# Graph aggregation, recurrent cell, causal attention and expert layers over 1354 rows

A Trainium2 kernel in raw Bass, and a series of changes to it. Each change is traced through the code, then its result is given.

The kernel handles 1354 rows as 11 tiles of 128, gathered into three groups that are 512, 512 and 384 columns wide. Each engine runs its own program: the PE multiplies and transposes into eight PSUM banks, ACT copies results out and applies table functions, the DVE does elementwise work and reductions, Pool supplies powers and constants, and the sync engine moves data. For attention, the PE stacks high and low parts of q and k through banks, ACT copies the stacks into `QS` and `KS`, and one list, `schedule`, drives the score maxima, key steps and value sums on the PE, ACT and DVE. Buffers and banks are reused throughout, and counting semaphores such as `s_st3`, `s_stack`, `s_vc` and `s_mxr` order each reuse.

## The inputs

The reference program's inputs, by name, type and shape:

~~~text
x: float32 [1354, 128]
adj: float32 [1354, 1354]
L0_gnn_W: float32 [128, 128]
L0_ffn_ln_w: float32 [128]
L0_ffn_ln_b: float32 [128]
L0_ffn_W: float32 [128, 128]
L0_ffn_b: float32 [128]
L1_gnn_W: float32 [128, 128]
L1_gnn_b: float32 [128]
L1_ffn_ln1_w: float32 [128]
L1_ffn_ln2_w: float32 [128]
L1_ffn_wq: float32 [128, 128]
L1_ffn_wk: float32 [64, 128]
L1_ffn_wv: float32 [64, 128]
L1_ffn_wo: float32 [128, 128]
L1_ffn_router_w: float32 [8, 128]
L1_ffn_w1: float32 [8, 341, 128]
L1_ffn_w2: float32 [8, 128, 341]
L1_ffn_w3: float32 [8, 341, 128]
L2_gnn_W: float32 [128]
L2_ffn_router_w1: float32 [128, 64]
L2_ffn_router_b1: float32 [64]
L2_ffn_router_w2: float32 [64, 6]
L2_ffn_router_b2: float32 [6]
L2_ffn_expert_w1: float32 [6, 128, 128]
L2_ffn_expert_b1: float32 [6, 128]
L2_ffn_expert_w2: float32 [6, 128, 128]
L2_ffn_expert_b2: float32 [6, 128]
L2_ffn_expert_w3: float32 [6, 128, 128]
L2_ffn_expert_b3: float32 [6, 128]
L3_gnn_W: float32 [128, 128]
L3_ffn_Wr: float32 [128, 8]
L3_ffn_br: float32 [8]
L3_ffn_W1: float32 [8, 128, 128]
L3_ffn_b1: float32 [8, 128]
L3_ffn_g1: float32 [8, 128]
L3_ffn_be1: float32 [8, 128]
L3_ffn_m1: float32 [8, 128]
L3_ffn_v1: float32 [8, 128]
L3_ffn_W2: float32 [8, 128, 128]
L3_ffn_b2: float32 [8, 128]
L3_ffn_g2: float32 [8, 128]
L3_ffn_be2: float32 [8, 128]
L3_ffn_m2: float32 [8, 128]
L3_ffn_v2: float32 [8, 128]
L3_ffn_Wo: float32 [8, 128, 128]
L3_ffn_bo: float32 [8, 128]
~~~

## The kernel

This version passes the check below. Parts that the changes do not touch are left out, as marked.

~~~python
from contextlib import ExitStack
import numpy as np
import concourse.bass as bass
from concourse import mybir
F32 = mybir.dt.float32
F32R = mybir.dt.float32r
ALU = mybir.AluOpType
ACT = mybir.ActivationFunctionType
AX = mybir.AxisListType
P = 128
T = 1354
NT = -(-T // P)
TP = NT * P
GROUPS = [range(4 * g, min(4 * g + 4, NT)) for g in range(-(-NT // 4))]
NG = len(GROUPS)
WIDTH = [P * len(g) for g in GROUPS]
COLS = [slice(512 * g, 512 * g + WIDTH[g]) for g in range(NG)]
FG = [range(3 * g, min(3 * g + 3, NT)) for g in range(-(-NT // 3))]
NF = len(FG)
FCOLS = [slice(P * g[0], P * (g[-1] + 1)) for g in FG]
EPS_LN = 1e-5
ITERS = 30
HID = 3 * P
EPS_RMS = 1e-6
EPS_BN = 1e-3
E1, E2, E3 = 8, 6, 8
MASKED = -1e30
GAIN = 100.0
HEADS, KV_HEADS, HD = 4, 2, 32
def tile(buf, t):
    return buf[:, t * P:(t + 1) * P]
def recurrent_slots(eng, slot):
    end = ITERS * NF
    def fixed(n):
        slot(lambda c: (n + c) % NF, lambda c: n + c + 1, lambda c: 0 <= n + c < end)
# ... lines 36 to 43 left out
    def __init__(self, n, at, expert, pair):
        self.n = n
        self.group = at % NG
        self.slot = at // NG % 2
        self.parity = at % 2
        self.expert = expert
        self.pair = pair
def expert_slots(eng, experts, lag, work, after=None):
    two = 2 * NG
    total = NG * experts
    def fixed(n):
        work(lambda c: Unit(n + c, n + c, (n + c) // NG, (n + c) // two) if 0 <= n + c < total else None)
    for n in range(two):
        fixed(n)
        if after and n in after:
            after[n]()
    with eng.Fori(0, experts // 2 - 2) as i:
# ... lines 61 to 64 left out
def wait_count(eng, semaphore, count):
    if not isinstance(count, int) or count > 0:
        eng.wait_ge(semaphore, count)
def build(nc, d, out, adj_lo_dram):
    ctx = ExitStack()
    with ctx:
        def sb(name, shape, dt=F32):
            return ctx.enter_context(nc.sbuf_tensor(name, shape, dt))
        def sem(name):
            return ctx.enter_context(nc.semaphore(name))
# ... lines 75 to 80 left out
        R = [sb(f"work{i}", [P, TP]) for i in range(5)]
# ... lines 82 to 154 left out
        PS = [ctx.enter_context(nc.psum_tensor(f"bank{b}", [P, 512], F32)) for b in range(8)]
# ... lines 156 to 208 left out
        s_v = sem("v_projected")
        s_vc = sem("v_copied")
        s_qr = sem("q_roped")
        s_qh = sem("q_hi_ready")
# ... lines 213 to 215 left out
        s_kl = sem("k_lo_ready")
        s_stack = sem("qk_stacked")
        s_mx = sem("scores_for_max")
        s_mxr = sem("scores_reduced")
# ... lines 220 to 265 left out
        QS = [adj_lo[:, h, :] for h in range(HEADS)]
        KS = [adj_lo[:, HEADS + v, :] for v in range(KV_HEADS)]
        QH, QL, KHL = (adj_lo[:, HEADS + KV_HEADS + n, :] for n in range(3))
        VA = R[0][:].rearrange("p (t v c) -> p t v c", v=KV_HEADS, c=2 * HD)
        PT = [R[1][:, 0:512], R[1][:, 512:1024], R[2][:, 0:512]]
        RL = R[2][:, 512:1024]
        YT = R[3]
        MT = R[4][:, 0:512].rearrange("p (t h c) -> p t h c", h=HEADS, c=HD)
        HB = [[R[1 + j][:, 512 * b:512 * b + 512] for j in range(3)] for b in range(2)]
        SB = [R[4][:, 512 * b:512 * b + 512] for b in range(2)]
        SMALL2 = [(a_w, "a_w"), (a_ln1, "a_ln1"), (a_ln2, "a_ln2"), (a_wo, "a_wo"), (a_router, "a_router"), (mask_f, "mask"),
                  (k_pad, "k_pad"), (descend, "descend"), (par2, "par2"), (bn, "bn"), (r2_w1, "r2_w1"), (r2_b1, "r2_b1"),
                  (r2_w2, "r2_w2"), (r2_b2, "r2_b2"), (r3_w, "r3_w"), (r3_b, "r3_b"), (b3, "b3")]
        def max_pieces(g, h):
            for t in GROUPS[g]:
                for c in range(g + 1):
                    yield t, 512 * c, (512 if c < g else (t - 4 * g + 1) * P), c
        def key_steps(g):
            for kt in range(GROUPS[g][-1] + 1):
                yield kt, max(0, kt - 4 * g) * P
        def stack_bank(g, n):
            return ((0, 1, 2, 7) if g < 2 else (3, 4, 5, 7))[(6 * (g % 2) + n) % 4]
        def keys_before(g, h):
            return sum(HEADS * len(list(key_steps(b))) for b in range(g)) + h * len(list(key_steps(g)))
        schedule = [("max", 0, h, piece) for h in range(HEADS) for piece in max_pieces(0, h)] + [("rows", 0, 0, None)]
        for g in range(NG):
            for h in range(HEADS):
                ahead = list(max_pieces(g + 1, h)) if g + 1 < NG else []
                steps = list(key_steps(g))
                for n, step in enumerate(steps):
                    schedule.append(("key", g, h, step))
                    take = len(ahead) // (len(steps) - n)
                    schedule += [("max", g + 1, h, piece) for piece in ahead[:take]]
                    ahead = ahead[take:]
# ... lines 300 to 304 left out
        def _(sp):
# ... lines 306 to 325 left out
            def moe_up(e):
                sp.dma_start(w_raw.rearrange("p (a n) -> p a n", a=1), d["moe_w13"][:, bass.ds(e, 1), :]).then_inc(s_raw, 16)
            def moe_down(e, s):
                sp.dma_start(w2[s].rearrange("p (a n) -> p a n", a=1), d["moe_w2"][:, bass.ds(e, 1), :]).then_inc(s_w2[s], 16)
# ... lines 330 to 346 left out
            for n, experts, src in ((0, E2, "l2_w"), (1, E3, "l3_w")):
                sems = s_exp[n]
                loaded = (sems["even_loaded"], sems["odd_loaded"])
                def load(e, s):
                    sp.dma_start(w2[s].rearrange("p (a n) -> p a n", a=1), d[src][:, bass.ds(e, 1), :]).then_inc(loaded[s], 16)
                if n == 0:
                    sp.wait_ge(s_my, NG * E1)
                else:
                    sp.wait_ge(s_exp[0]["product3"], 3 * E2)
                load(0, 0)
# ... lines 357 to 362 left out
        def _(pe):
# ... lines 364 to 379 left out
            def aggregate(q, self_loop):
# ... lines 381 to 389 left out
                for c in range(NG):
                    for k in GROUPS[-1]:
                        last = tile_product(k, c, False, k == NT - 1 and not (self_loop and c == NG - 1))
                    if self_loop and c == NG - 1:
                        for k in GROUPS[-1]:
                            last = self_product(k, stop=k == NT - 1)
# ... lines 396 to 398 left out
            def tile_product(k, c, first, end):
                dst = PS[c][:, 0:WIDTH[c]]
                mm(dst, tile(split_hi, k), adj_hi[:, k, COLS[c]], start=first, stop=False)
                mm(dst, tile(split_hi, k), adj_lo[:, k, COLS[c]], start=False, stop=False)
                return mm(dst, tile(split_lo, k), adj_hi[:, k, COLS[c]], start=False, stop=end)
            def self_product(k, stop=False):
                dst = tile(PS[k // 4], k % 4)
                mm(dst, tile(split_hi, k), ident_r[:], start=False, stop=False)
                return mm(dst, tile(split_lo, k), ident_r[:], start=False, stop=stop)
            def mix(q, w):
                for g in range(NG):
                    pe.wait_ge(s_aggt, NG * q + g + 1)
                    for t in GROUPS[g]:
                        dst = tile(PS[3 + g], t % 4)
                        if w is None:
                            last = nc.tensor.transpose(dst, tile(R[1], t), ident[:])
                        else:
                            last = mm(dst, tile(R[1], t), gnn_w[:, w, :], start=True, stop=True)
                    last.then_inc(s_mix, 1)
            pe.wait_ge(s_small, 8 * 16)
            aggregate(0, True)
            mix(0, 0)
            pe.wait_ge(s_f0_w, 1)
            def slot(place, count, valid):
                if valid(2):
                    g = place(2)
                    pe.wait_ge(s_h2, count(2))
                    for n, t in enumerate(FG[g]):
                        last = nc.tensor.transpose(tile(PS[g], n), tile(R[0], t), ident[:])
                    last.then_inc(s_tr, 1)
                if valid(1):
                    g = place(1)
                    pe.wait_ge(s_ht, count(1))
                    for n, t in enumerate(FG[g]):
                        last = mm(tile(PS[NF + g], n), tile(R[2], t), f0_m[:], start=True, stop=True)
                    last.then_inc(s_p, 1)
            recurrent_slots(pe, slot)
            aggregate(1, True)
            mix(1, 1)
            def transpose_operand(n):
                for g in range(NG):
                    pe.wait_ge(s_tin, NG * n + g + 1)
                    for t in GROUPS[g]:
                        last = nc.tensor.transpose(tile(PS[g], t % 4), tile(R[0], t), ident[:])
                    last.then_inc(s_tt, 1)
            def three(dst, a_hi, a_lo, b_hi, b_lo, start=True, stop=True):
                mm(dst, a_hi, b_hi, start=start, stop=False)
                mm(dst, a_hi, b_lo, start=False, stop=False)
                return mm(dst, a_lo, b_hi, start=False, stop=stop)
            transpose_operand(0)
            pe.wait_ge(s_wlo, 1)
            for g in range(NG):
                pe.wait_ge(s_tlo, NG if g == 1 else g + 1)
                if g == 2:
                    pe.wait_ge(s_kr, 1)
                banks = (0, 1, 2) if g == 1 else (3, 4, 5)
                for n, b in enumerate(banks):
                    w = slice(P * n, P * (n + 1))
                    last = three(PS[b][:, 0:WIDTH[g]], a_whi[:, w], a_wlo[:, w], split_hi[:, COLS[g]], split_lo[:, COLS[g]])
                last.then_inc(s_q, 1)
                if g == 2:
                    pe.wait_ge(s_vc, 1)
                for t in GROUPS[g]:
                    last = three(PS[6 + g % 2][:, (t % 4) * 64:(t % 4 + 1) * 64], tile(split_hi, t), tile(split_lo, t),
                                 a_whi[:, 384:448], a_wlo[:, 384:448])
                last.then_inc(s_v, 1)
            pe.wait_ge(s_selected, 2)
            pe.wait_ge(s_kr, 2)
            pe.wait_ge(s_vc, 2)
            for g in range(NG):
                pe.wait_ge(s_kr, g + 1)
                pe.wait_ge(s_ql, g + 1)
                for n in range(HEADS + KV_HEADS):
                    if n == HEADS:
                        pe.wait_ge(s_kl, g + 1)
                    before = (HEADS + KV_HEADS) * g + n - 4
                    if before >= 0 and not (g == 2 and n < 3):
                        pe.wait_ge(s_stack, before + 1)
                    dst = PS[stack_bank(g, n)][0:96, 0:WIDTH[g]]
                    if n < HEADS:
                        mm(dst, select_q[:, 96 * n:96 * (n + 1)], QH[:, COLS[g]], start=True, stop=False)
                        last = mm(dst, select_q[:, 96 * (HEADS + n):96 * (HEADS + n + 1)], QL[:, COLS[g]], start=False, stop=True)
                    else:
                        last = mm(dst, select_k[:, 96 * (n - HEADS):96 * (n - HEADS + 1)], KHL[:, COLS[g]], start=True, stop=True)
                    last.then_inc(s_st3, 1)
            pe.wait_ge(s_stack, 2 * (HEADS + KV_HEADS))
            n_max = n_key = n_head = 0
            pending = []
            def values(n, g, h, step, first_key, last_key):
                kt, o = step
                pe.wait_ge(s_e, n + 1)
                mm(PS[5 + (g * HEADS + h) % 2][0:2 * HD, o:WIDTH[g]], VA[:, kt, h // 2, :], PT[n % 3][:, 0:WIDTH[g] - o],
                   start=first_key, stop=last_key).then_inc(s_pv, 1)
            for kind, g, h, item in schedule:
                if kind == "max":
                    t, k0, width, c = item
                    if n_max >= 3:
                        pe.wait_ge(s_mxr, n_max - 2)
                    dst = PS[n_max % 3]
                    last = mm(dst[:, 0:width], QS[h][0:96, t * P:(t + 1) * P], KS[h // 2][0:96, k0:k0 + width], start=True, stop=c < g)
                    if c == g:
                        last = mm(dst[:, width - P:width], ident_r[:], mask[:, 0:P], start=False, stop=True)
                    last.then_inc(s_mx, 1)
                    n_max += 1
                elif kind == "rows":
                    if g == 0:
                        pe.wait_ge(s_stack, NG * (HEADS + KV_HEADS))
                    pe.wait_ge(s_m, g + 1)
                    for t in GROUPS[g]:
                        last = nc.tensor.transpose(tile(PS[7], t % 4), R[4][:, (t % 4) * P:(t % 4 + 1) * P], ident[:])
                    last.then_inc(s_mt, 1)
                elif kind == "key":
                    kt, o = item
                    if kt == 0 and h == 0:
                        pe.wait_ge(s_mrow, g + 1)
                        pe.wait_ge(s_vc, NG)
                        pe.wait_ge(s_pads, 1 + KV_HEADS)
                    if n_key >= 2:
                        pe.wait_ge(s_e, n_key - 1)
                    dst = PS[3 + n_key % 2]
                    diagonal = kt >= 4 * g
                    last = mm(dst[:, 0:WIDTH[g] - o], KS[h // 2][:, kt * P:(kt + 1) * P], QS[h][:, 512 * g + o:512 * g + WIDTH[g]],
                              start=True, stop=not diagonal)
                    if diagonal:
                        last = mm(dst[:, 0:P], ident_r[:], mask[:, P:2 * P], start=False, stop=True)
                    last.then_inc(s_sc, 1)
                    if kt == 0 and n_head >= 2:
                        pe.wait_ge(s_yl, n_head - 1)
                    if len(pending) > 0:
                        values(*pending.pop(0))
                    pending.append((n_key, g, h, item, kt == 0, kt == GROUPS[g][-1]))
                    n_key += 1
                else:
                    values(*pending.pop(0))
                    n_head += 1
            for g in range(NG):
                pe.wait_ge(s_y, g + 1)
                if g == 0:
                    pe.wait_ge(s_mxr, n_max)
                for t in GROUPS[g]:
                    last = mm(tile(PS[g], t % 4), tile(YT, t), a_wo[:], start=True, stop=True)
                last.then_inc(s_wo, 1)
            transpose_operand(1)
            pe.wait_ge(s_tlo, 2 * NG)
            for t in range(NT):
                last = three(PS[6][:, t * 8:t * 8 + 8], tile(split_hi, t), tile(split_lo, t), a_rhi[:], a_rlo[:])
            last.then_inc(s_lgp, 1)
            def moe(unit):
                up, down = unit(0), unit(-1)
                if up:
                    s, g = up.slot, up.group
                    if g == 0:
                        pe.wait_ge(s_mlo, up.expert + 1)
                    for j in range(3):
                        wait_count(pe, s_mh, up.n * 3 + (j - 1))
                        for b in (0, 2):
                            w = slice(HID * (b // 2) + P * j, HID * (b // 2) + P * (j + 1))
                            last = three(PS[b + (up.parity + j) % 2][:, 0:WIDTH[g]], w_hi[s][:, w], w_lo[s][:, w], split_hi[:, COLS[g]], split_lo[:, COLS[g]])
                        last.then_inc(s_mp, 1)
                if down:
                    s, g = down.slot, down.group
                    if g == 0:
                        pe.wait_ge(s_w2[s], down.pair * 16 + 16)
                    pe.wait_ge(s_mh, down.n * 3 + 3)
                    wait_count(pe, s_ma, down.n - 1)
                    for t in GROUPS[g]:
                        for j in range(3):
                            last = mm(tile(PS[4 + down.parity], t % 4), tile(HB[down.parity][j], t % 4), w2[s][:, j * P:(j + 1) * P],
                                      start=j == 0, stop=j == 2)
                    last.then_inc(s_my, 1)
            expert_slots(pe, E1, 1, moe)
# ... lines 570 to 588 left out
                def after_slot(m):
                    if m >= 3:
                        product(m - 3)
                    if m <= 4:
                        transposed(m - 2)
# ... lines 594 to 637 left out
        def _(act):
            order = [0]
            def link(ins):
                order[0] += 1
                ins.then_inc(s_act, 1)
                act.wait_ge(s_act, order[0])
            for k in range(NT):
                act.wait_ge(s_adj[k % 4], 16 * (k // 4 + 1))
                nc.scalar.activation(adj_hi[:, k, :], R[k % 4][:], ACT.Copy).then_inc(s_adj_hi, 1)
            act.wait_ge(s_deg_row, 1)
            for g in range(NG):
                ins = nc.scalar.activation(R[4][0:1, COLS[g]], PS[g][0:1, 0:WIDTH[g]], ACT.Copy)
            ins.then_inc(s_deg_sb, 1)
            def hi_part(n):
                for g in range(NG):
                    act.wait_ge(s_feat, NG * n + g + 1)
                    nc.scalar.activation(split_hi[:, COLS[g]], R[0][:, COLS[g]], ACT.Copy).then_inc(s_hi, 1)
            def copy_aggregate(q):
                for g in range(NG):
                    act.wait_ge(s_agg, NG * q + g + 1)
                    if q == 2:
                        ins = nc.scalar.activation(R[1][:, COLS[g]], PS[g][:, 0:WIDTH[g]], ACT.Identity, scale=l2_scale[:, 0:1])
                    else:
                        ins = nc.scalar.activation(R[1][:, COLS[g]], PS[g][:, 0:WIDTH[g]], ACT.Copy)
                    ins.then_inc(s_aggt, 1)
            hi_part(0)
# ... lines 664 to 669 left out
            act.wait_ge(s_select, 16)
            nc.scalar.activation(select_q, w2_both[:], ACT.Copy).then_inc(s_selected, 1)
            nc.scalar.preload_act_table(ACT.Sigmoid)
            def slot(place, count, valid):
                if valid(3):
                    c = FCOLS[place(3)]
                    act.wait_ge(s_h1, count(3))
                    nc.scalar.activation(R[1][:, c], R[0][:, c], ACT.Sigmoid, scale=1 / GAIN).then_inc(s_sg, 1)
                if valid(4):
                    c = FCOLS[place(4)]
                    act.wait_ge(s_h, count(4))
                    nc.scalar.activation(R[1][:, c], R[0][:, c], ACT.Tanh, scale=1 / GAIN).then_inc(s_t, 1)
                if valid(2):
                    g = place(2)
                    act.wait_ge(s_tr, count(2))
                    nc.scalar.activation(R[2][:, FCOLS[g]], PS[g][:, 0:P * len(FG[g])], ACT.Copy).then_inc(s_ht, 1)
            recurrent_slots(act, slot)
            act.wait_ge(s_select, 32)
            nc.scalar.activation(select_k, w2_both[:, 0:2 * 96], ACT.Copy).then_inc(s_selected, 1)
            hi_part(1)
            copy_aggregate(1)
            for g in range(NG):
                act.wait_ge(s_pre, g + 1)
                nc.scalar.activation(R[2][:, COLS[g]], R[2][:, COLS[g]], ACT.Tanh).then_inc(s_tanh1, 1)
            def squares(n):
                for g in range(NG):
                    if n == 0:
                        act.wait_ge(s_xn, g + 1)
                    else:
                        act.wait_ge(s_x2, g + 1)
                    for t in GROUPS[g]:
                        ins = nc.scalar.activation(tile(R[1], t), tile(xn, t), ACT.Square, accum_out=ssq[:, t:t + 1])
                    ins.then_inc(s_sq3, 1)
            def operand_hi(n):
                for g in range(NG):
                    act.wait_ge(s_tt, NG * n + g + 1)
                    nc.scalar.activation(split_hi[:, COLS[g]], PS[g][:, 0:WIDTH[g]], ACT.Copy).then_inc(s_thi, 1)
            act.wait_ge(s_small2, 16 * len(SMALL2))
            nc.scalar.activation(a_whi[:], a_w[:], ACT.Copy, scale=a_ln1[:, 0:1])
            nc.scalar.activation(a_rhi[:], a_router[:], ACT.Copy, scale=a_ln2[:, 0:1])
            nc.scalar.activation(r2_hi[:], r2_w1[:], ACT.Copy)
            nc.scalar.activation(r3_hi[:], r3_w[:], ACT.Copy).then_inc(s_whi, 1)
            squares(0)
            operand_hi(0)
            def copy_stacks(g):
                w = WIDTH[g]
                for n, dst in enumerate(QS + KS):
                    act.wait_ge(s_st3, (HEADS + KV_HEADS) * g + n + 1)
                    nc.scalar.activation(dst[0:96, COLS[g]], PS[stack_bank(g, n)][0:96, 0:w], ACT.Copy).then_inc(s_stack, 1)
            for g in range(NG):
                act.wait_ge(s_qr, g + 1)
                nc.scalar.activation(QH[:, COLS[g]], R[1][:, COLS[g]], ACT.Copy).then_inc(s_qh, 1)
                act.wait_ge(s_kr, g + 1)
                nc.scalar.activation(KHL[0:64, COLS[g]], R[2][0:64, COLS[g]], ACT.Copy).then_inc(s_kh, 1)
                act.wait_ge(s_v, g + 1)
                n = len(GROUPS[g])
                nc.scalar.activation(VA[:, 4 * g:4 * g + n, :, 0:HD],
                                     PS[6 + g % 2][:, 0:64 * n].rearrange("p (t v c) -> p t v c", v=KV_HEADS, c=HD), ACT.Copy).then_inc(s_vc, 1)
                if g > 1:
                    copy_stacks(g - 2)
            copy_stacks(NG - 2)
            copy_stacks(NG - 1)
            n_key = 0
            finished = None
            def copy_head(g, h):
                act.wait_ge(s_pv, keys_before(g, h) + len(list(key_steps(g))))
                if h == 0 and g > 0:
                    act.wait_ge(s_y, g)
                bank = PS[5 + (g * HEADS + h) % 2]
                nc.scalar.activation(YT[HD * h:HD * (h + 1), COLS[g]], bank[0:HD, 0:WIDTH[g]], ACT.Copy)
                nc.scalar.activation(RL[HD * h:HD * (h + 1), 0:WIDTH[g]], bank[HD:2 * HD, 0:WIDTH[g]], ACT.Copy).then_inc(s_yl, 1)
            for kind, g, h, item in schedule:
                if kind == "head":
                    finished = (g, h)
                elif kind == "rows":
                    act.wait_ge(s_mt, g + 1)
                    for hh in range(HEADS):
                        ins = nc.scalar.activation(QS[hh][96:128, COLS[g]], PS[7][HD * hh:HD * (hh + 1), 0:WIDTH[g]], ACT.Copy)
                    ins.then_inc(s_mrow, 1)
                elif kind == "key":
                    kt, o = item
                    act.wait_ge(s_sc, n_key + 1)
                    if n_key >= 3:
                        act.wait_ge(s_pv, n_key - 2)
                    nc.scalar.activation(PT[n_key % 3][:, 0:WIDTH[g] - o], PS[3 + n_key % 2][:, 0:WIDTH[g] - o], ACT.Exp,
                                         scale=float(HD) ** -0.5).then_inc(s_e, 1)
                    n_key += 1
                    if kt == 1 and finished:
                        copy_head(*finished)
                        finished = None
            copy_head(*finished)
            squares(1)
            operand_hi(1)
            def router_exp(n):
                act.wait_ge(s_lg, n + 1)
                nc.scalar.activation(probs[:], lg[:], ACT.Exp).then_inc(s_ex, 1)
            def split_moe(s, count):
                act.wait_ge(s_raw, count)
                nc.scalar.activation(w_hi[s][:], w_raw, ACT.Copy, scale=a_ln2[:, 0:1]).then_inc(s_mhi, 1)
            def moe(unit):
                up = unit(0)
                if not up:
                    return
                w = WIDTH[up.group]
                for j in range(3):
                    b = (up.parity + j) % 2
                    act.wait_ge(s_mp, up.n * 3 + (j + 1))
                    nc.scalar.activation(SB[b][:, 0:w], PS[b][:, 0:w], ACT.Silu).then_inc(s_ms, 1)
                if up.group == 1 and unit(NG):
                    split_moe(1 - up.slot, up.expert * 16 + 32)
            split_moe(0, 16)
            router_exp(0)
            nc.scalar.preload_act_table(ACT.Silu)
# ... lines 783 to 785 left out
            def expert_layer(n, experts, after):
                sems = s_exp[n]
                def hidden(layer, u):
                    act.wait_ge(sems[f"product{layer}"], u.n + 1)
                    w = WIDTH[u.group]
                    nc.scalar.activation(HB[u.parity][layer - 1][:, 0:w], PS[2 * (layer - 1) + u.parity][:, 0:w], ACT.Relu,
                                         scale=pcol[u.slot][:, 2 * layer - 2:2 * layer - 1],
                                         bias=pcol[u.slot][:, 2 * layer - 1:2 * layer]).then_inc(sems[f"hidden{layer}"], 1)
                def work(unit):
                    one, two, ahead = unit(0), unit(-1), unit(NG)
                    if one:
                        hidden(1, one)
                    if two:
                        hidden(2, two)
                    if one and one.group == 1 and ahead:
                        split_expert(n, ahead.slot, ahead.pair * 16 + 16)
                expert_slots(act, experts, 1, work, after)
            def split_expert(n, s, count):
                sems = s_exp[n]
                act.wait_ge(sems["odd_loaded" if s else "even_loaded"], count)
                nc.scalar.activation(w_hi[s][:, 0:P], w2[s][:, 0:P], ACT.Copy).then_inc(sems["w1_hi"], 1)
            def transposed_weights(n, experts):
                def copy(g):
                    act.wait_ge(s_wt, NG * n + g + 1)
                    nc.scalar.activation(R[3][0:experts, COLS[g]], PS[7][0:experts, 0:WIDTH[g]], ACT.Copy).then_inc(s_wtc, 1)
                return {2 + g: (lambda g=g: copy(g)) for g in range(NG)}
            operand_hi(2)
# ... lines 813 to 817 left out
            def second_exp():
                act.wait_ge(s_m2, 1)
                nc.scalar.activation(rt[:, 5, :], rt[:, 4, :], ACT.Exp).then_inc(s_e2, 1)
# ... lines 821 to 828 left out
        def _(pool):
            order = [0]
            def link(ins):
                order[0] += 1
                ins.then_inc(s_pool, 1)
                pool.wait_ge(s_pool, order[0])
# ... lines 835 to 839 left out
            def rstd(n, scale=None):
                for g in range(NG):
# ... lines 842 to 847 left out
                    link(nc.gpsimd.tensor_tensor(rs[:, c], rs[:, c], power[:, c], ALU.pow))
                    if scale is dinv and g == 0:
                        pool.wait_ge(s_deg, 1)
                        nc.gpsimd.tensor_tensor(dinv[:], deg1[:], power[:], ALU.pow).then_inc(s_dinv, 1)
                        pool.wait_ge(s_dinv, 1)
                    if isinstance(scale, float):
                        ins = nc.gpsimd.tensor_scalar(rss[:, c], rs[:, c], scale, None, ALU.mult)
                    else:
                        ins = nc.gpsimd.tensor_tensor(rss[:, c], rs[:, c], scale[:, c], ALU.mult)
                    ins.then_inc(s_rstd, 1)
# ... lines 858 to 879 left out
            def rms(n):
                for g in range(NG):
                    c = slice(GROUPS[g][0], GROUPS[g][-1] + 1)
                    pool.wait_ge(s_sq3, NG * n + g + 1)
                    link(nc.gpsimd.tensor_scalar(ssq[:, c], ssq[:, c], 1 / P, EPS_RMS, ALU.mult, ALU.add))
                    nc.gpsimd.tensor_tensor(rnorm[:, c], ssq[:, c], power[:, c], ALU.pow).then_inc(s_rms, 1)
            rstd(3)
            rms(0)
            pool.wait_ge(s_tt, NG)
            nc.gpsimd.memset(VA[:, :, :, HD:2 * HD], 1.0).then_inc(s_pads, 1)
            pool.wait_ge(s_pads, 1)
            pool.wait_ge(s_small2, 16 * len(SMALL2))
            pool.wait_ge(s_adj_out, 16)
            for v in range(KV_HEADS):
                nc.gpsimd.tensor_scalar(KS[v][96:128, :], ones[96:128, 0:1].to_broadcast([32, TP]), k_pad[96:128, 0:1], None,
                                        ALU.mult).then_inc(s_pads, 1)
                pool.wait_ge(s_pads, v + 2)
            pool.wait_ge(s_small2, 16 * len(SMALL2))
            for v in (3, 8):
                link(nc.gpsimd.tensor_scalar(bn[:, v, :], bn[:, v, :], EPS_BN, None, ALU.add))
# ... lines 900 to 906 left out
        def _(dve):
            order = [0]
            def link(ins):
                order[0] += 1
                ins.then_inc(s_dve, 1)
                dve.wait_ge(s_dve, order[0])
            def adj_tile(k):
                dve.wait_ge(s_adj_hi, k + 1)
                nc.vector.tensor_tensor(adj_lo[:, k, :], R[k % 4][:], adj_hi[:, k, :].bitcast(F32), ALU.subtract).then_inc(s_adj_lo, 1)
# ... lines 916 to 923 left out
            def normalise(dst, n, ready, groups=GROUPS):
                for group in groups:
                    dve.wait_ge(s_rstd, NG * n + group[-1] // 4 + 1)
                    for t in group:
                        ins = nc.vector.tensor_scalar(tile(dst, t), tile(x, t), mv[:, t, 0:1], rss[:, t:t + 1], ALU.subtract, ALU.mult)
                    ins.then_inc(ready, 1)
            def lo_part(n):
                for g in range(NG):
                    dve.wait_ge(s_hi, NG * n + g + 1)
                    nc.vector.tensor_tensor(split_lo[:, COLS[g]], R[0][:, COLS[g]], split_hi[:, COLS[g]].bitcast(F32), ALU.subtract).then_inc(s_lo, 1)
            def operand_lo(n):
                for g in range(NG):
                    dve.wait_ge(s_thi, NG * n + g + 1)
                    nc.vector.tensor_tensor(split_lo[:, COLS[g]], PS[g][:, 0:WIDTH[g]], split_hi[:, COLS[g]].bitcast(F32), ALU.subtract).then_inc(s_tlo, 1)
            def times_rms(n):
                for g in range(NG):
                    dve.wait_ge(s_rms, NG * n + g + 1)
                    for t in GROUPS[g]:
                        ins = nc.vector.tensor_scalar(tile(R[0], t), tile(xn, t), rnorm[:, t:t + 1], None, ALU.mult)
                    ins.then_inc(s_tin, 1)
            def over(small, experts):
                return small.unsqueeze(2).to_broadcast([P, NT, experts])
            def softmax_begin(n, experts, bias):
# ... lines 947 to 949 left out
                if bias is None:
                    link(nc.vector.tensor_copy(l, src))
                else:
                    link(nc.vector.tensor_tensor(l, src, bias[:, 0:experts].unsqueeze(1).to_broadcast([P, NT, experts]), ALU.add))
                link(nc.vector.tensor_reduce(rt[:, 0, :], l, AX.X, ALU.max))
                nc.vector.tensor_tensor(l, l, over(rt[:, 0, :], experts), ALU.subtract).then_inc(s_lg, 1)
            def softmax_end(n, experts):
                p = probs[:, :, 0:experts]
                dve.wait_ge(s_ex, n + 1)
                link(nc.vector.tensor_reduce(rt[:, 0, :], p, AX.X, ALU.add))
                link(nc.vector.reciprocal(rt[:, 1, :], rt[:, 0, :]))
                link(nc.vector.tensor_tensor(p, p, over(rt[:, 1, :], experts), ALU.mult))
            def best(onehot, src, experts, value):
                sc = score[:, :, 0:experts]
                link(nc.vector.tensor_reduce(rt[:, value, :], src, AX.X, ALU.max))
                link(nc.vector.tensor_tensor(sc, src, over(rt[:, value, :], experts), ALU.is_equal))
                link(nc.vector.tensor_tensor(sc, sc, descend[:, 0:experts].unsqueeze(1).to_broadcast([P, NT, experts]), ALU.mult))
                link(nc.vector.tensor_reduce(rt[:, 0, :], sc, AX.X, ALU.max))
                link(nc.vector.tensor_tensor(onehot, sc, over(rt[:, 0, :], experts), ALU.is_equal))
            def top2(experts):
                f, s2, l, p = (b[:, :, 0:experts] for b in (first, second, lg, probs))
                best(f, p, experts, 2)
                link(nc.vector.scalar_tensor_tensor(l, f, -2.0, p, ALU.mult, ALU.add))
                best(s2, l, experts, 3)
            def accumulate(dst_bank, s, g):
                for t in GROUPS[g]:
                    ins = nc.vector.scalar_tensor_tensor(tile(x, t), tile(dst_bank, t % 4), wcol[s][:, t:t + 1], tile(x, t), ALU.mult, ALU.add)
                return ins
            def later_layers():
                dve.wait_ge(s_small2, 16 * len(SMALL2))
                dve.wait_ge(s_whi, 1)
                nc.vector.scalar_tensor_tensor(a_wlo[:], a_w[:], a_ln1[:, 0:1], a_whi[:].bitcast(F32), ALU.mult, ALU.subtract).then_inc(s_wlo, 1)
# ... lines 982 to 991 left out
                for g in range(NG):
                    bq, br, bk = (0, 1, 2) if g == 1 else (3, 4, 5)
                    w, c = WIDTH[g], COLS[g]
                    dve.wait_ge(s_q, g + 1)
# ... lines 996 to 1007 left out
                link(nc.vector.memset(R[4][:, 0:512], 0.0))
                n_max = 0
                finished = None
                def divide(g):
                    dve.wait_ge(s_yl, HEADS * (g + 1))
                    link(nc.vector.reciprocal(RL[:, 0:WIDTH[g]], RL[:, 0:WIDTH[g]]))
                    nc.vector.tensor_tensor(YT[:, COLS[g]], YT[:, COLS[g]], RL[:, 0:WIDTH[g]], ALU.mult).then_inc(s_y, 1)
                for kind, g, h, item in schedule:
                    if kind == "max":
                        t, k0, width, c = item
                        dve.wait_ge(s_mx, n_max + 1)
                        nc.vector.tensor_reduce(mxc[:, t * HEADS + h, c:c + 1], PS[n_max % 3][:, 0:width], AX.X, ALU.max).then_inc(s_mxr, 1)
                        n_max += 1
                    elif kind == "rows":
                        n = len(GROUPS[g]) * HEADS
                        dve.wait_ge(s_mxr, n_max)
                        link(nc.vector.tensor_reduce(m_neg[:, 0:n], mxc[:, 4 * g * HEADS:4 * g * HEADS + n, 0:g + 1], AX.X, ALU.max))
                        link(nc.vector.tensor_scalar(m_hi[:, 0:n], m_neg[:, 0:n], -1.0, None, ALU.mult))
                        if g > 0:
                            dve.wait_ge(s_mt, g)
                        nt = len(GROUPS[g])
                        hi3 = m_hi[:, 0:n].bitcast(F32).rearrange("p (t h) -> p t h", h=HEADS)
                        nc.vector.tensor_copy(MT[:, 0:nt, :, 0], hi3)
# ... lines 1031 to 1034 left out
                    elif h == HEADS - 1:
                        finished = g
                    if finished is not None and (kind == "head" and h == 0 or kind == "max" and c == 0 and t > 4 * g):
                        divide(finished)
                        finished = None
# ... lines 1040 to 1047 left out
                def split_moe(s, count):
                    dve.wait_ge(s_mhi, count)
                    nc.vector.scalar_tensor_tensor(w_lo[s][:], w_raw, a_ln2[:, 0:1], w_hi[s][:].bitcast(F32), ALU.mult, ALU.subtract).then_inc(s_mlo, 1)
                def moe(unit):
                    up, down, ahead = unit(0), unit(-1), unit(NG)
                    if up:
                        w = WIDTH[up.group]
                        for j in range(3):
# ... lines 1056 to 1058 left out
                            nc.vector.tensor_tensor(HB[up.parity][j][:, 0:w], SB[b][:, 0:w], PS[2 + b][:, 0:w], ALU.mult).then_inc(s_mh, 1)
                        if up.group == 1 and ahead:
                            split_moe(ahead.slot, ahead.expert + 1)
                    if down:
# ... lines 1063 to 1090 left out
                def add_bias_term(n):
                    def add(g):
                        dve.wait_ge(s_exp[n]["accumulated"], g + 2)
                        dve.wait_ge(s_b3, NG * n + g + 1)
                        nc.vector.tensor_tensor(x[:, COLS[g]], x[:, COLS[g]], PS[6][:, 0:WIDTH[g]], ALU.add).then_inc(s_badd, 1)
                        dve.wait_ge(s_badd, NG * n + g + 1)
                    return {3 + g: (lambda g=g: add(g)) for g in range(NG)}
                def split_expert(n, par, e, s):
                    sems = s_exp[n]
                    nc.vector.tensor_copy(pcol[s][:].unsqueeze(2), par[:, :, bass.ds(e, 1)])
                    dve.wait_ge(sems["w1_hi"], e + 1)
                    nc.vector.tensor_tensor(w_lo[s][:, 0:P], w2[s][:, 0:P], w_hi[s][:, 0:P].bitcast(F32), ALU.subtract).then_inc(sems["w1_lo"], 1)
                def expert_layer(n, experts, par, after):
                    sems = s_exp[n]
                    def work(unit):
                        one, three_, ahead = unit(0), unit(-2), unit(NG)
                        if one and one.group == 1 and ahead:
                            wait_count(dve, sems["hidden2"], one.n - 1)
                            split_expert(n, par, ahead.expert, ahead.slot)
# ... lines 1110 to 1123 left out
                def best_two():
                    softmax_end(1, E2)
                    top2(E2)
                    nc.vector.tensor_tensor(rt[:, 4, :], rt[:, 3, :], rt[:, 2, :], ALU.subtract).then_inc(s_m2, 1)
# ... lines 1128 to 1158 left out
                def weigh_all():
                    softmax_end(2, E3)
                    nc.vector.tensor_copy(wgt[:], probs[:]).then_inc(s_wgt, 1)
                    dve.wait_ge(s_wgt, 2)
# ... lines 1163 to 1239 left out
        def _(sp):
            sp.wait_ge(s_final, 1)
            full = NT - 1
            sp.dma_start(out[0:full * P, :].rearrange("(t p) c -> p t c", p=P),
                         x[:, 0:full * P].rearrange("p (t c) -> p t c", c=P)).then_inc(s_out, 16)
            sp.dma_start(out[full * P:T, :], x[0:T - full * P, full * P:]).then_inc(s_out, 16)
            sp.wait_ge(s_out, 32)
def kernel(**inputs):
# ... lines 1248 to 1251 left out
    def rep(v):
        return np.broadcast_to(v, (P,) + v.shape)
# ... lines 1254 to 1268 left out
    }
    inv_freq = 1.0 / 10000.0 ** (np.arange(0, HD, 2, dtype=f32) / HD)
    freqs = np.outer(np.arange(TP, dtype=f32), inv_freq).astype(f32)
    emb = np.concatenate([freqs, freqs], axis=-1)
    sign = np.where(np.arange(HD) < HD // 2, -1, 1).astype(f32)[:, None]
    arrays["cos"] = np.tile(np.cos(emb).T, (P // HD, 1)).astype(f32)
    arrays["sin"] = np.tile(np.sin(emb).T * sign, (P // HD, 1)).astype(f32)
    def rotated(w):
        return w.reshape(-1, 2, HD // 2, P)[:, ::-1].reshape(w.shape)
    wq, wk, wv = a["L1_ffn_wq"], a["L1_ffn_wk"], a["L1_ffn_wv"]
    arrays["a_w"] = np.concatenate([wq, rotated(wq), wk, rotated(wk), wv]).T
# ... lines 1280 to 1288 left out
    select_q = np.zeros((P, 2 * HEADS, 96), f32)
    select_k = np.zeros((P, KV_HEADS, 96), f32)
    lane = np.arange(HD)
    for h in range(HEADS):
        select_q[HD * h + lane, h, lane] = 1
        select_q[HD * h + lane, h, HD + lane] = 1
        select_q[HD * h + lane, HEADS + h, 2 * HD + lane] = 1
    for v in range(KV_HEADS):
        for part, first_row in enumerate((0, 64, 0)):
            select_k[first_row + HD * v + lane, v, HD * part + lane] = 1
    arrays["select_q"] = select_q.reshape(P, -1)
    arrays["select_k"] = select_k.reshape(P, -1)
# ... lines 1301 to 1309 left out
    def layers3(w1, w2, w3):
        return np.concatenate([w.transpose(1, 0, 2) for w in (w1, w2, w3)], axis=2)
    def columns(v, n=8):
        full = np.zeros((P, n), f32)
        full[:, :v.shape[0]] = v.T
        return full
# ... lines 1316 to 1340 left out
    for name, v in arrays.items():
        sent[f"in_{name}"] = np.ascontiguousarray(v)
        d[name] = nc.dram_tensor(f"in_{name}", v.shape, F32, kind="ExternalInput").ap()
    out = nc.dram_tensor("out_x", (T, P), F32, kind="ExternalOutput").ap()
    adj_lo_dram = nc.dram_tensor("adj_lo_store", (P, NT, TP), F32).ap()
# ... lines 1346 to 1349 left out
~~~

## The check

Each version is built for the chip and then run in the instruction-level simulator with its race detector on. The run must end, and the outputs must be finite and agree with the reference within bounds. A version can fail by a data race (a PSUM bank conflict among them), a semaphore race, a deadlock, NaN or inf, wrong values, a read of memory that it has not written, or a refusal by the build. The simulator fills memory that was never written with NaN and refuses most reads of bytes that still belong to an earlier tile.

## Change 1, to the kernel above

~~~diff
--- before.py
+++ after.py
@@ -471,8 +471,8 @@
                 for n in range(HEADS + KV_HEADS):
                     if n == HEADS:
                         pe.wait_ge(s_kl, g + 1)
-                    before = (HEADS + KV_HEADS) * g + n - 4
-                    if before >= 0 and not (g == 2 and n < 3):
+                    before = (HEADS + KV_HEADS) * g + n - (4 if g < 2 or n >= 4 else 6)
+                    if before >= 0:
                         pe.wait_ge(s_stack, before + 1)
                     dst = PS[stack_bank(g, n)][0:96, 0:WIDTH[g]]
                     if n < HEADS:
@@ -483,6 +483,7 @@
                     last.then_inc(s_st3, 1)
             pe.wait_ge(s_stack, 2 * (HEADS + KV_HEADS))
             n_max = n_key = n_head = 0
+            max_0 = HEADS * len(list(max_pieces(0, 0)))
             pending = []
             def values(n, g, h, step, first_key, last_key):
                 kt, o = step
@@ -494,6 +495,8 @@
                     t, k0, width, c = item
                     if n_max >= 3:
                         pe.wait_ge(s_mxr, n_max - 2)
+                    if n_max == max_0:
+                        pe.wait_ge(s_stack, NG * (HEADS + KV_HEADS))
                     dst = PS[n_max % 3]
                     last = mm(dst[:, 0:width], QS[h][0:96, t * P:(t + 1) * P], KS[h // 2][0:96, k0:k0 + width], start=True, stop=c < g)
                     if c == g:
@@ -501,8 +504,6 @@
                     last.then_inc(s_mx, 1)
                     n_max += 1
                 elif kind == "rows":
-                    if g == 0:
-                        pe.wait_ge(s_stack, NG * (HEADS + KV_HEADS))
                     pe.wait_ge(s_m, g + 1)
                     for t in GROUPS[g]:
                         last = nc.tensor.transpose(tile(PS[7], t % 4), R[4][:, (t % 4) * P:(t % 4 + 1) * P], ident[:])
@@ -511,6 +512,7 @@
                     kt, o = item
                     if kt == 0 and h == 0:
                         pe.wait_ge(s_mrow, g + 1)
+                        pe.wait_ge(s_stack, NG * (HEADS + KV_HEADS))
                         pe.wait_ge(s_vc, NG)
                         pe.wait_ge(s_pads, 1 + KV_HEADS)
                     if n_key >= 2:
~~~

The change replaces the group-2 exemption in the PE's stacking loop with an offset of 6 for `n < 4`, and moves the full `s_stack` wait from "rows" to the later "max" and "key" steps. Two things are to be checked: whether each stacking matmul waits for the `s_stack` count that frees its `stack_bank`, and whether `PS[7]` is fully read before the first "rows" transposes.

The copies in `copy_stacks` raise `s_stack` once each, six per group in order, so copy `n` of group `g` brings it to 6g + n + 1. For `g == 2` and `n < 4` the new offset of 6 gives waits for 7, 8, 9 and 10. `stack_bank(2, 3)` is bank 7. `stack_bank(1, 5)` takes index 11 % 4 = 3 of `(0, 1, 2, 7)`, bank 7 as well, and its copy is number 12. With the count at 10, ACT can still be reading `PS[7]`, partitions 0 to 95, while the PE writes the same partitions. The Trainium skill's page "PSUM — Partial Sum Buffer" makes that a collision, so this is a data race.

`schedule` opens with 4 × 4 = 16 "max" pieces and then "rows", so the test `n_max == max_0` first succeeds after the "rows" transposes. Up to there the highest `s_stack` count awaited is 14, while bank 7's last copy is number 16. That is a second fault on `PS[7]`, but the stacking matmul stands earlier in the PE's program and is met first.

Verdict: it fails with a data race.

Result: the version failed with a data race.

~~~text
PsumBankConflict: PSUM bank conflict (core 0): PE WRITE(bank7) and the earlier Activation READ(bank7) both use PSUM bank 7, partitions 0-31, and nothing orders them: the earlier instruction is Activation instruction #441 and engine PE is only synchronized with Activation instructions through #439. Two engines may not access one 2048-byte PSUM bank within the same 32-partition quadrant at the same time, reads included and whether or not their bytes overlap (here partitions 0-95 on Activation and 0-95 on PE): the bank is one single-ported RAM per partition and the hardware does not arbitrate. On trn2 the NEFF runs to completion and NRT reports TRAINIUM_NC_ERROR_TYPE_PSUM_COLLISION (NRT_EXEC_COMPLETED_WITH_ERR, code 1004), a colliding read can return corrupted data and a colliding Activation or DVE write is mostly dropped; measured for every pairing of a PE write, an Activation read or write and a DVE read or write in one block, clean across quadrants and across banks. Order the two with a semaphore wait, or put them on different banks. (neuron-cc's scheduler fences such pairs, in a pass concourse does not run; Tile serializes the accesses to each PSUM bank.)
[cut]
~~~

## Change 2, to the kernel above

This one passes the check and is taken as given; a later change starts from it.

~~~diff
--- before.py
+++ after.py
@@ -483,6 +483,7 @@
                     last.then_inc(s_st3, 1)
             pe.wait_ge(s_stack, 2 * (HEADS + KV_HEADS))
             n_max = n_key = n_head = 0
+            max_0 = HEADS * len(list(max_pieces(0, 0)))
             pending = []
             def values(n, g, h, step, first_key, last_key):
                 kt, o = step
~~~

## Change 3, to the kernel above

~~~diff
--- before.py
+++ after.py
@@ -511,6 +511,7 @@
                     kt, o = item
                     if kt == 0 and h == 0:
                         pe.wait_ge(s_mrow, g + 1)
+                        pe.wait_ge(s_stack, NG * (HEADS + KV_HEADS))
                         pe.wait_ge(s_vc, NG)
                         pe.wait_ge(s_pads, 1 + KV_HEADS)
                     if n_key >= 2:
@@ -723,8 +724,9 @@
                 nc.scalar.activation(KHL[0:64, COLS[g]], R[2][0:64, COLS[g]], ACT.Copy).then_inc(s_kh, 1)
                 act.wait_ge(s_v, g + 1)
                 n = len(GROUPS[g])
+                half = 256 * (g % 2)
                 nc.scalar.activation(VA[:, 4 * g:4 * g + n, :, 0:HD],
-                                     PS[6 + g % 2][:, 0:64 * n].rearrange("p (t v c) -> p t v c", v=KV_HEADS, c=HD), ACT.Copy).then_inc(s_vc, 1)
+                                     PS[6][:, half:half + 64 * n].rearrange("p (t v c) -> p t v c", v=KV_HEADS, c=HD), ACT.Copy).then_inc(s_vc, 1)
                 if g > 1:
                     copy_stacks(g - 2)
             copy_stacks(NG - 2)
~~~

The change adds a full `s_stack` wait before each group's first key step and makes the ACT copy into `VA` read alternating halves of `PS[6]`. Two things are to be checked: whether the added `s_stack` count is reached without needing later PE work, and whether the columns copied into `VA` are those that the PE's V projection wrote before raising `s_v`.

`copy_stacks` runs for groups 0, 1 and 2 with six copies each, raising `s_stack` to 18, which is `NG * (HEADS + KV_HEADS)`. Each copy waits for `s_st3`, which the PE raises 18 times in its stacking loop, before `schedule` starts. "rows" of group 0 already waits for the same 18. The added wait needs no later PE work.

The PE writes V with `PS[6 + g % 2]`, so groups 0, 1 and 2 use banks 6, 7 and 6, each from column 0. For `g` = 1 ACT now reads `PS[6][:, 256:512]` once `s_v` is 2. Before writing group 2 into bank 6, the PE has `pe.wait_ge(s_vc, 1)`, which group 0's copy satisfies. Group 2's matmuls into columns 0 to 191 can therefore run during ACT's group-1 read. The bytes differ, but bank and quadrants are the same, a collision by the Trainium skill's page "PSUM — Partial Sum Buffer".

The columns read are also not group 1's V, which lies in bank 7. The race is met first, at the read itself, before outputs are compared.

Verdict: it fails with a data race.

Result: the version failed with a data race.

~~~text
PsumBankConflict: PSUM bank conflict (core 0): Activation READ(bank6) and the earlier PE WRITE(bank6) both use PSUM bank 6, partitions 0-31, and nothing orders them: the earlier instruction is PE instruction #1074 and engine Activation is only synchronized with PE instructions through #1056. Two engines may not access one 2048-byte PSUM bank within the same 32-partition quadrant at the same time, reads included and whether or not their bytes overlap (here partitions 0-127 on PE and 0-127 on Activation): the bank is one single-ported RAM per partition and the hardware does not arbitrate. On trn2 the NEFF runs to completion and NRT reports TRAINIUM_NC_ERROR_TYPE_PSUM_COLLISION (NRT_EXEC_COMPLETED_WITH_ERR, code 1004), a colliding read can return corrupted data and a colliding Activation or DVE write is mostly dropped; measured for every pairing of a PE write, an Activation read or write and a DVE read or write in one block, clean across quadrants and across banks. Order the two with a semaphore wait, or put them on different banks. (neuron-cc's scheduler fences such pairs, in a pass concourse does not run; Tile serializes the accesses to each PSUM bank.)
[cut]
~~~

## Change 4, on top of change 2

~~~diff
--- before.py
+++ after.py
@@ -495,6 +495,8 @@
                     t, k0, width, c = item
                     if n_max >= 3:
                         pe.wait_ge(s_mxr, n_max - 2)
+                    if n_max == max_0:
+                        pe.wait_ge(s_stack, NG * (HEADS + KV_HEADS))
                     dst = PS[n_max % 3]
                     last = mm(dst[:, 0:width], QS[h][0:96, t * P:(t + 1) * P], KS[h // 2][0:96, k0:k0 + width], start=True, stop=c < g)
                     if c == g:
@@ -502,8 +504,6 @@
                     last.then_inc(s_mx, 1)
                     n_max += 1
                 elif kind == "rows":
-                    if g == 0:
-                        pe.wait_ge(s_stack, NG * (HEADS + KV_HEADS))
                     pe.wait_ge(s_m, g + 1)
                     for t in GROUPS[g]:
                         last = nc.tensor.transpose(tile(PS[7], t % 4), R[4][:, (t % 4) * P:(t % 4 + 1) * P], ident[:])
@@ -512,6 +512,7 @@
                     kt, o = item
                     if kt == 0 and h == 0:
                         pe.wait_ge(s_mrow, g + 1)
+                        pe.wait_ge(s_stack, NG * (HEADS + KV_HEADS))
                         pe.wait_ge(s_vc, NG)
                         pe.wait_ge(s_pads, 1 + KV_HEADS)
                     if n_key >= 2:
~~~

The change moves the PE's full `s_stack` wait from the first "rows" step to the "max" step at `n_max == max_0` and to each group's first "key" step. Two things are to be checked: whether ACT's last `copy_stacks` read of `PS[7]` is ordered before the first "rows" transposes, and whether banks 3 to 5 are free of stack copies before key and value matmuls.

`stack_bank(2, 3)` is bank 7, and its copy is number 6 · 2 + 3 + 1 = 16 of those that raise `s_stack`. On the PE, the last stacking matmul (`g` = 2, `n` = 5) waits for 14, and the line after the loop asks for 12. `schedule` begins with 16 "max" pieces, `n_max` 0 to 15, and then "rows". `max_0` is 16, so the wait in the "max" branch first applies to a group-1 piece, after "rows".

What "rows" keeps is `pe.wait_ge(s_m, g + 1)`. The DVE's "rows" branch works on 16 reductions counted by `s_mxr`, whose products read group 0 columns of `QS` and `KS`, that is copies 1 to 6. Copy 16 can still be reading `PS[7]`, partitions 0 to 95, when the transposes write all 128 partitions of that bank: a data race.

For banks 3 to 5, the entry after "rows" is the key step with `kt == 0 and h == 0`. Its added wait for 18 covers copies 13, 14, 15, 17 and 18 before any key or value matmul, so that place holds, but too late for the transposes.

Verdict: it fails with a data race.

Result: the version failed with a data race.

~~~text
PsumBankConflict: PSUM bank conflict (core 0): PE WRITE(bank7) and the earlier Activation READ(bank7) both use PSUM bank 7, partitions 0-31, and nothing orders them: the earlier instruction is Activation instruction #445 and engine PE is only synchronized with Activation instructions through #443. Two engines may not access one 2048-byte PSUM bank within the same 32-partition quadrant at the same time, reads included and whether or not their bytes overlap (here partitions 0-95 on Activation and 0-127 on PE): the bank is one single-ported RAM per partition and the hardware does not arbitrate. On trn2 the NEFF runs to completion and NRT reports TRAINIUM_NC_ERROR_TYPE_PSUM_COLLISION (NRT_EXEC_COMPLETED_WITH_ERR, code 1004), a colliding read can return corrupted data and a colliding Activation or DVE write is mostly dropped; measured for every pairing of a PE write, an Activation read or write and a DVE read or write in one block, clean across quadrants and across banks. Order the two with a semaphore wait, or put them on different banks. (neuron-cc's scheduler fences such pairs, in a pass concourse does not run; Tile serializes the accesses to each PSUM bank.)
[cut]
~~~
